# A change to a kernel

A Trainium2 kernel in Tile. Each change is traced through the code before it is run; then its result is given, and at the end why.

## The kernel

This version passes the check below.

~~~python
import math
from contextlib import ExitStack
import numpy as np
import concourse.bass as bass
import concourse.tile as tile
from concourse import mybir
from concourse.masks import make_causal_mask, make_identity
from concourse._compat import with_exitstack
F32 = mybir.dt.float32
U8 = mybir.dt.uint8
U32 = mybir.dt.uint32
AF = mybir.ActivationFunctionType
ALU = mybir.AluOpType
AX = mybir.AxisListType
P = 128
B, S, D = 32, 128, 128
DC = 96
NG = 4
G = B // NG
H, DH = 16, 8
E = 8
CLAMP = 10000.0
FLT_MAX = float(np.finfo(np.float32).max)
CAUSAL = -3.0e38
def rope_angles(n):
    inv = (1.0 / np.float32(10000.0) ** (np.arange(0, DH, 2, dtype=np.float32) / np.float32(DH))).astype(np.float32)
    ang = np.arange(n, dtype=np.float32)[:, None] * inv[None, :]
    return np.cos(ang).astype(np.float32), np.sin(ang).astype(np.float32)
def rope_by_position():
    c, s = rope_angles(S)
    c8, s8 = np.concatenate([c, c], axis=1), np.concatenate([-s, s], axis=1)
    return np.tile(c8, (1, 2 * H)), np.tile(s8, (1, 2 * H))
def rope_by_head():
    c, s = rope_angles(H)
    c8, s8 = np.stack([c, c], axis=-1).reshape(-1), np.stack([-s, s], axis=-1).reshape(-1)
    return np.tile(c8, 2), np.tile(s8, 2)
def constants():
    cos0, sin0 = rope_by_position()
    cos1, sin1 = rope_by_head()
    pairs = np.zeros((E, E // 2, P), np.float32)
    ones = np.zeros((E, E, P), np.float32)
    for e in range(E):
        pairs[e, e // 2, (e % 2) * 64 : (e % 2) * 64 + 64] = 1.0
        ones[e, e, :] = 1.0
    order = np.arange(E, 0, -1, dtype=np.float32)
    return {"cos0": cos0, "sin0": sin0, "cos1": cos1, "sin1": sin1, "pick_pair": pairs, "pick_one": ones, "order": order}
@with_exitstack
def decoder(ctx: ExitStack, tc: tile.TileContext, a: dict, out: bass.AP, stop: int = 6):
    nc = tc.nc
    PSUM = bass.MemoryType.PSUM
    cpool = ctx.enter_context(tc.tile_pool(name="const", bufs=1))
    xpool = ctx.enter_context(tc.tile_pool(name="resid", bufs=1))
    act = ctx.enter_context(tc.tile_pool(name="act", bufs=2))
    small = ctx.enter_context(tc.tile_pool(name="small", bufs=4))
    ps_s = ctx.enter_context(tc.tile_pool(name="ps_s", bufs=2, space=PSUM))
    ps_t = ctx.enter_context(tc.tile_pool(name="ps_t", bufs=2, space=PSUM))
    ps_a = ctx.enter_context(tc.tile_pool(name="ps_a", bufs=2, space=PSUM))
    ps_m = ctx.enter_context(tc.tile_pool(name="ps_m", bufs=2, space=PSUM))
    def bank(pool):
        return pool.tile([P, 512], F32, tag="bank", name="bank")
    def load(name, shape, src, dtype=F32, pool=cpool):
        t = pool.tile(shape, dtype, tag=name, name=name)
        nc.sync.dma_start(t, src)
        return t
    def load_row(name, n):
        return load(name + "_row", [P, n], a[name].partition_broadcast(P))
    X = []
    for g in range(G):
        X.append(xpool.tile([P, NG, D], F32, tag=f"x{g}", name=f"x{g}"))
    CTX = []
    for g in range(G):
        CTX.append(xpool.tile([P, NG, DC], F32, tag=f"c{g}", name=f"c{g}"))
    def load_x(g):
        nc.sync.dma_start(X[g], a["x"][g * NG : (g + 1) * NG].rearrange("b p d -> p b d"))
    load_x(0)
    w_qkv0 = load("w_qkv0", [D, 384], a["w_qkv0"])
    b_qkv0 = load_row("b_qkv0", 384)
    cos0 = load("cos0", [P, 256], a["cos0"])
    sin0 = load("sin0", [P, 256], a["sin0"])
    w_o0 = load("w_o0", [D, D], a["w_o0"])
    b_o0 = load_row("b_o0", D)
    for g in range(1, G):
        load_x(g)
    w_xq0 = load("w_xq0", [D, D], a["w_xq0"])
    w_xkv0 = load("w_xkv0", [DC, 256], a["w_xkv0"])
    b_xqkv0 = load_row("b_xqkv0", 384)
    w_xo0 = load("w_xo0", [D, D], a["w_xo0"])
    b_xo0 = load_row("b_xo0", D)
    for g in range(G):
        nc.sync.dma_start(CTX[g], a["ctx"][g * NG : (g + 1) * NG].rearrange("b p d -> p b d"))
    order = load_row("order", E)
    w_r0 = load("w_r0", [D, E], a["w_r0"])
    b_r0 = load_row("b_r0", E)
    pick_pair = load("pick_pair", [E, E // 2, P], a["pick_pair"])
    w_m1 = load("w_m1", [D, 5, P], a["w_m1"].rearrange("d (c f) -> d c f", f=P))
    w_m3 = load("w_m3", [D, 5, P], a["w_m3"].rearrange("d (c f) -> d c f", f=P))
    w_m2 = load("w_m2", [P, 5, D], a["w_m2"].rearrange("(c p) d -> p c d", p=P))
    w_qkv1 = load("w_qkv1", [D, 384], a["w_qkv1"])
    b_qkv1 = load_row("b_qkv1", 384)
    cos1 = load_row("cos1", 256)
    sin1 = load_row("sin1", 256)
    w_o1 = load("w_o1", [D, D], a["w_o1"])
    b_o1 = load_row("b_o1", D)
    w_lat = load("w_lat", [D, 384], a["w_lat"])
    w_ctx = load("w_ctx", [DC, 256], a["w_ctx"])
    g_lx = load_row("g_lx", DC)
    b_lx = load_row("b_lx", DC)
    g_ll = load_row("g_ll", D)
    b_ll = load_row("b_ll", D)
    g_qk = load_row("g_qk", 384)
    w_xo1 = load("w_xo1", [D, D], a["w_xo1"])
    b_xo1 = load_row("b_xo1", D)
    keep = load("keep", [P, B * S], a["keep"].partition_broadcast(P), U8)
    w_r1 = load("w_r1", [D, E], a["w_r1"])
    b_r1 = load_row("b_r1", E)
    pick_one = load("pick_one", [E, E, P], a["pick_one"])
    b_f1 = load("b_f1", [P, E * 4], a["b_f1"])
    b_f2 = load("b_f2", [E, D], a["b_f2"])
    ident = cpool.tile([P, P], F32, tag="ident", name="ident")
    make_identity(nc, ident)
    causal = cpool.tile([P, P], F32, tag="causal", name="causal")
    make_causal_mask(nc, causal, CAUSAL)
    half = cpool.tile([P, 24], F32, tag="half", name="half")
    nc.gpsimd.memset(half, 0.5)
    mhalf = cpool.tile([P, NG], F32, tag="mhalf", name="mhalf")
    nc.gpsimd.memset(mhalf, -0.5)
    ones = cpool.tile([P, P], F32, tag="ones", name="ones")
    nc.gpsimd.memset(ones, 1.0)
    share = cpool.tile([P, P], F32, tag="share", name="share")
    nc.gpsimd.memset(share, 1.0 / S)
    QP, VT = [], []
    for r in range(2):
        qp = cpool.tile([P, 2, H, 32], F32, tag=f"qp{r}", name=f"qp{r}")
        nc.gpsimd.memset(qp, 0.0)
        QP.append(qp)
    for r in range(3):
        vt = cpool.tile([P, H, 32], F32, tag=f"vt{r}", name=f"vt{r}")
        nc.gpsimd.memset(vt, 0.0)
        nc.gpsimd.memset(vt[:, :, DH], 1.0)
        VT.append(vt)
    turn = [0]
    def evacuate(dst, src):
        turn[0] ^= 1
        if turn[0]:
            nc.scalar.copy(dst, src)
        else:
            nc.vector.tensor_copy(dst, src)
    def wide(t, shape, axis):
        return t.unsqueeze(axis).to_broadcast(shape)
    def layernorm(src, dst, d):
        st = small.tile([P, NG, 6], F32, tag="ln_st", name="ln_st")
        mv = small.tile([P, NG, 2], F32, tag="ln_mv", name="ln_mv")
        for i in range(NG):
            nc.vector.bn_stats(st[:, i, :], src[:, i, :])
            nc.vector.bn_aggr(mv[:, i, :], st[:, i, :])
        rs = small.tile([P, NG], F32, tag="ln_rs", name="ln_rs")
        nc.gpsimd.tensor_scalar(rs, mv[:, :, 1], 1e-5, None, ALU.add)
        nc.gpsimd.tensor_tensor(rs, rs, mhalf, ALU.pow)
        for i in range(NG):
            nc.vector.tensor_scalar(
                dst[:, i, :], src[:, i, :], mv[:, i, 0:1], rs[:, i : i + 1], ALU.subtract, ALU.mult
            )
    def transposed(src, d, tag):
        ps = bank(ps_m)
        for i in range(NG):
            nc.tensor.transpose(ps[:d, i * P : (i + 1) * P], src[:, i, :], ident)
        t = act.tile([d, NG * P], F32, tag=tag, name=tag)
        evacuate(t, ps[:d, :])
        return t
    def normed(g):
        xn = act.tile([P, NG, D], F32, tag="xn", name="xn")
        layernorm(X[g], xn, D)
        return xn
    def add_bias(g, row):
        nc.gpsimd.tensor_tensor(X[g], X[g], wide(row, [P, NG, D], 1), ALU.add)
    def project_out(on, w, xs, ps):
        nc.tensor.transpose(ps[:, :P], on, ident)
        oT = act.tile([D, P], F32, tag="oT", name="oT")
        nc.scalar.copy(oT, ps[:, :P])
        nc.tensor.matmul(ps[:, P : 2 * P], oT, w, start=True, stop=True)
        nc.vector.tensor_tensor(xs, ps[:, P : 2 * P], xs, ALU.add)
    def heads_to_partitions(qp, scale=None):
        qkT = act.tile([P, 2, 4, P], F32, tag="qkT", name="qkT")
        for s in range(2):
            ps = bank(ps_m)
            for n in range(4):
                nc.tensor.transpose(ps[:, n * P : (n + 1) * P], qp[:, s, 4 * n : 4 * n + 4, :].rearrange("p h w -> p (h w)"), ident)
            dst = qkT[:, s].rearrange("p n t -> p (n t)")
            if s == 0 and scale is not None:
                nc.scalar.activation(dst, ps, AF.Copy, scale=scale)
            else:
                nc.scalar.copy(dst, ps)
        return qkT
    def scores(st, j, mode, scale=1.0, nan_sums=None):
        qkT = st["qkT"]
        s3 = bank(ps_s).rearrange("p (n k) -> p n k", k=P)
        rows = slice(32 * j, 32 * j + DH)
        for n in range(4):
            nc.tensor.matmul(s3[:, n, :], qkT[rows, 0, n, :], qkT[rows, 1, n, :], start=True, stop=True)
        e = act.tile([P, 4, P], F32, tag="e", name="e", bufs=4)
        ef = e.rearrange("p n k -> p (n k)")
        mx = small.tile([P, 4], F32, tag="mx", name="mx")
        if mode == "causal":
            nc.vector.tensor_tensor(e, s3, wide(causal, [P, 4, P], 1), ALU.add)
            nc.vector.tensor_reduce(mx, e, AX.X, ALU.max)
            nc.gpsimd.tensor_tensor(e, e, wide(mx, [P, 4, P], 2), ALU.subtract)
        else:
            nc.vector.tensor_reduce(mx, s3, AX.X, ALU.max)
            if mode == "clip":
                nc.vector.tensor_scalar(mx, mx, CLAMP, -CLAMP, ALU.min, ALU.max)
            nc.vector.tensor_tensor(e, s3, wide(mx, [P, 4, P], 2), ALU.subtract)
        if mode == "clip":
            nc.scalar.activation(ef, ef, AF.Exp, accum_out=nan_sums[:, j : j + 1])
            low = small.tile([P, 4], F32, tag="low", name="low")
            nc.gpsimd.tensor_scalar(low, mx, -1.0, -CLAMP, ALU.mult, ALU.add)
            nc.scalar.activation(low, low, AF.Exp)
            nc.vector.scalar_tensor_tensor(e, e, 1.0, wide(low, [P, 4, P], 2), ALU.min, ALU.max)
        else:
            nc.scalar.activation(ef, ef, AF.Exp, scale=scale)
        st["e"][j] = e
    def values(st, j):
        e, vt = st["e"].pop(j), st["vt"]
        if j == 0:
            st["av"] = bank(ps_a)
        tp = bank(ps_t)
        for n in range(4):
            nc.tensor.transpose(tp[:, n * P : (n + 1) * P], e[:, n, :], ident)
        eT = act.tile([P, 4, P], F32, tag="eT", name="eT", bufs=3)
        nc.scalar.copy(eT.rearrange("p n k -> p (n k)"), tp)
        for n in range(4):
            nc.tensor.matmul(
                st["av"][32 * n : 32 * n + 32, j * P : (j + 1) * P], vt[:, 4 * n + j, :], eT[:, n, :], start=True, stop=True
            )
    def weighed(st, on):
        sums = act.tile([P, 4 * P], F32, tag="sums", name="sums")
        nc.scalar.copy(sums, st["av"])
        ps = bank(ps_a)
        for j in range(4):
            nc.tensor.transpose(ps[:, j * P : (j + 1) * P], sums[:, j * P : (j + 1) * P], ident)
        by_head = ps.rearrange("p (j n w) -> p n j w", n=4, w=32)
        rz = small.tile([P, 4, 4], F32, tag="rz", name="rz")
        nc.vector.reciprocal(rz, by_head[:, :, :, DH])
        for n in range(4):
            nc.vector.tensor_tensor(
                on[:, 4 * n : 4 * n + 4, :], by_head[:, n, :, :DH], wide(rz[:, n, :], [P, 4, DH], 2), ALU.mult
            )
        return ps
    def pipelined(steps, front, first, second, tail):
        todo = [(r, j) for r in range(B) for j in range(steps)]
        lag = 2
        states = {0: front(0)}
        def later(r, j):
            second(states[r], j)
            if j == steps - 1:
                tail(states.pop(r))
        for n, (r, j) in enumerate(todo):
            first(states[r], j)
            if j == min(1, steps - 1) and r + 1 < B:
                states[r + 1] = front(r + 1)
            if n >= lag:
                later(*todo[n - lag])
        for rj in todo[-lag:]:
            later(*rj)
    def grouped(prepare):
        made = {}
        def of(r):
            g, i = divmod(r, NG)
            if g not in made:
                made[g] = prepare(g)
            if i == 2 and g + 1 < G:
                made[g + 1] = prepare(g + 1)
            return made[g]
        return of
    def self_attention(w_qkv, b_qkv, cos, sin, interleaved, w_o, b_o, mode):
        def prepare(g):
            xT = transposed(normed(g), D, "xT")
            add_bias(g, b_o)
            return xT
        group = grouped(prepare)
        def front(r):
            i = r % NG
            xT = group(r)
            ps = bank(ps_m)
            nc.tensor.matmul(ps[:, :384], xT[:, i * P : (i + 1) * P], w_qkv, start=True, stop=True)
            qk = act.tile([P, 256], F32, tag="qk", name="qk")
            nc.vector.tensor_tensor(qk, ps[:, :256], b_qkv[:, :256], ALU.add)
            vt = VT[r % 3]
            nc.vector.tensor_tensor(
                vt[:, :, :DH],
                ps[:, 256:384].rearrange("p (h d) -> p h d", d=DH),
                b_qkv[:, 256:].rearrange("p (h d) -> p h d", d=DH),
                ALU.add,
            )
            t1 = act.tile([P, 256], F32, tag="t1", name="t1")
            t2 = act.tile([P, 256], F32, tag="t2", name="t2")
            nc.vector.tensor_tensor(t1, qk, cos, ALU.mult)
            split = "p (h u) -> p u h" if interleaved else "p (h u d) -> p u h d"
            sizes = {"u": 2} if interleaved else {"u": 2, "d": DH // 2}
            q3, n3, t3 = (t.rearrange(split, **sizes) for t in (qk, sin, t2))
            for u in range(2):
                nc.gpsimd.tensor_tensor(t3[:, u], q3[:, 1 - u], n3[:, u], ALU.mult)
            qp = QP[r % 2]
            nc.vector.tensor_tensor(
                qp.rearrange("p s h w -> p (s h) w")[:, :, :DH],
                t1.rearrange("p (h d) -> p h d", d=DH),
                t2.rearrange("p (h d) -> p h d", d=DH),
                ALU.add,
            )
            return {"r": r, "qkT": heads_to_partitions(qp), "vt": vt, "e": {}}
        def tail(st):
            g, i = divmod(st["r"], NG)
            on = act.tile([P, H, DH], F32, tag="on", name="on")
            ps = weighed(st, on)
            project_out(on.rearrange("p h d -> p (h d)"), w_o, X[g][:, i, :], ps)
        pipelined(4, front, lambda st, j: scores(st, j, mode, scale=1.0 / math.sqrt(DH)), values, tail)
    def cross_attention_16():
        with tc.tile_pool(name="xatt", bufs=1) as hold:
            nan_sums = hold.tile([P, B * 4], F32, tag="nan", name="nan_sums")
            ON = [hold.tile([P, NG, D], F32, tag=f"on{g}", name=f"on{g}") for g in range(G)]
            VM = [hold.tile([P, NG, D], F32, tag=f"vm{g}", name=f"vm{g}") for g in range(G)]
            def prepare(g):
                xT = transposed(normed(g), D, "xT")
                cT = transposed(CTX[g], DC, "cT")
                add_bias(g, b_xo0)
                return xT, cT
            group = grouped(prepare)
            def front(r):
                i = r % NG
                xT, cT = group(r)
                ps = bank(ps_m)
                nc.tensor.matmul(ps[:, :128], xT[:, i * P : (i + 1) * P], w_xq0, start=True, stop=True)
                nc.tensor.matmul(ps[:, 128:384], cT[:, i * P : (i + 1) * P], w_xkv0, start=True, stop=True)
                qp, vt = QP[r % 2], VT[r % 3]
                nc.vector.tensor_tensor(
                    qp.rearrange("p s h w -> p (s h) w")[:, :, :DH],
                    ps[:, :256].rearrange("p (h d) -> p h d", d=DH),
                    b_xqkv0[:, :256].rearrange("p (h d) -> p h d", d=DH),
                    ALU.add,
                )
                nc.vector.tensor_tensor(
                    vt[:, :, :DH],
                    ps[:, 256:384].rearrange("p (h d) -> p h d", d=DH),
                    b_xqkv0[:, 256:].rearrange("p (h d) -> p h d", d=DH),
                    ALU.add,
                )
                return {"r": r, "qkT": heads_to_partitions(qp, scale=DH**-0.5), "vt": vt, "e": {}}
            def first(st, j):
                scores(st, j, "clip", nan_sums=nan_sums[:, 4 * st["r"] : 4 * st["r"] + 4])
            def tail(st):
                g, i = divmod(st["r"], NG)
                pv = weighed(st, ON[g][:, i, :].rearrange("p (h d) -> p h d", d=DH))[:, :D]
                nc.tensor.matmul(pv, share, st["vt"][:, :, :DH], start=True, stop=True)
                nc.scalar.copy(VM[g][:, i, :], pv)
            pipelined(4, front, first, values, tail)
            odd = hold.tile([P, B * 4], F32, tag="odd", name="odd")
            nc.vector.tensor_tensor(odd, nan_sums, nan_sums, ALU.not_equal)
            odd1 = hold.tile([P, 1], F32, tag="odd1", name="odd1")
            nc.vector.tensor_reduce(odd1, odd, AX.X, ALU.max)
            pf = bank(ps_m)
            nc.tensor.matmul(pf[:, :1], ones, odd1, start=True, stop=True)
            flag = hold.tile([P, 1], F32, tag="flag", name="flag")
            nc.vector.tensor_copy(flag, pf[:, :1])
            for g in range(G):
                nc.vector.copy_predicated(
                    ON[g].rearrange("p b d -> p (b d)"),
                    flag.bitcast(U32).to_broadcast([P, NG * D]),
                    VM[g].rearrange("p b d -> p (b d)"),
                )
                for i in range(NG):
                    project_out(ON[g][:, i, :], w_xo0, X[g][:, i, :], bank(ps_a))
    def first_greatest(src, mask):
        m = small.tile([P, NG], F32, tag="fg_m", name="fg_m")
        nc.vector.tensor_reduce(m, src, AX.X, ALU.max)
        nc.vector.tensor_tensor(mask, src, wide(m, [P, NG, E], 2), ALU.is_equal)
        nc.vector.tensor_tensor(mask, mask, wide(order, [P, NG, E], 1), ALU.mult)
        w = small.tile([P, NG], F32, tag="fg_w", name="fg_w")
        nc.vector.tensor_reduce(w, mask, AX.X, ALU.max)
        nc.vector.tensor_tensor(mask, mask, wide(w, [P, NG, E], 2), ALU.is_equal)
        return m
    def routed(xT, w_r, b_r, over_probabilities):
        ps = bank(ps_m)
        p3 = ps[:, : NG * E].rearrange("p (b e) -> p b e", e=E)
        for i in range(NG):
            nc.tensor.matmul(p3[:, i, :], xT[:, i * P : (i + 1) * P], w_r, start=True, stop=True)
        def t(tag):
            return small.tile([P, NG, E], F32, tag=tag, name=tag)
        l, e, m1, m2, l2 = t("rt_l"), t("rt_e"), t("rt_m1"), t("rt_m2"), t("rt_l2")
        total = small.tile([P, NG], F32, tag="rt_t", name="rt_t")
        nc.vector.tensor_tensor(l, p3, wide(b_r, [P, NG, E], 1), ALU.add)
        if over_probabilities:
            top = small.tile([P, NG], F32, tag="rt_top", name="rt_top")
            nc.vector.tensor_reduce(top, l, AX.X, ALU.max)
            nc.vector.tensor_tensor(l, l, wide(top, [P, NG, E], 2), ALU.subtract)
            nc.scalar.activation(e, l, AF.Exp)
            nc.vector.tensor_reduce(total, e, AX.X, ALU.add)
            nc.vector.reciprocal(total, total)
            nc.vector.tensor_tensor(e, e, wide(total, [P, NG, E], 2), ALU.mult)
            first_greatest(e, m1)
            nc.vector.scalar_tensor_tensor(l2, m1, -4.0, e, ALU.mult, ALU.add)
            first_greatest(l2, m2)
        else:
            top = first_greatest(l, m1)
            nc.vector.tensor_tensor(e, l, wide(top, [P, NG, E], 2), ALU.subtract)
            nc.scalar.activation(e, e, AF.Exp)
            nc.vector.scalar_tensor_tensor(l2, m1, CAUSAL, l, ALU.mult, ALU.add)
            first_greatest(l2, m2)
        nc.vector.tensor_tensor(m1, m1, m2, ALU.add)
        nc.vector.tensor_tensor(e, e, m1, ALU.mult)
        nc.vector.tensor_reduce(total, e, AX.X, ALU.add)
        nc.vector.reciprocal(total, total)
        nc.vector.tensor_tensor(e, e, wide(total, [P, NG, E], 2), ALU.mult)
        pt = bank(ps_m)
        for i in range(NG):
            nc.tensor.transpose(pt[:E, i * P : (i + 1) * P], e[:, i, :], ident)
        gT = act.tile([E, NG * P], F32, tag="gT", name="gT")
        nc.scalar.copy(gT, pt[:E, :])
        return gT
    def gated_experts():
        with tc.tile_pool(name="moe0", bufs=2) as hp:
            for g in range(G):
                xn = normed(g)
                xT = transposed(xn, D, "xT")
                gT = routed(xT, w_r0, b_r0, False)
                hT = []
                for c in range(5):
                    p1, p3 = bank(ps_s), bank(ps_t)
                    nc.tensor.matmul(p1, w_m1[:, c, :], xT, start=True, stop=True)
                    nc.tensor.matmul(p3, w_m3[:, c, :], xT, start=True, stop=True)
                    h = hp.tile([P, NG * P], F32, tag=f"h{c}", name=f"h{c}")
                    nc.scalar.activation(h, p1, AF.Silu)
                    nc.vector.tensor_tensor(h, p3, h, ALU.mult)
                    if c < 4:
                        pg = bank(ps_m)
                        nc.tensor.matmul(pg, pick_pair[:, c, :], gT, start=True, stop=True)
                        nc.vector.tensor_tensor(h, pg, h, ALU.mult)
                    hT.append(h)
                po = bank(ps_a)
                for i in range(NG):
                    for c in range(5):
                        nc.tensor.matmul(
                            po[:, i * P : (i + 1) * P], hT[c][:, i * P : (i + 1) * P], w_m2[:, c, :],
                            start=(c == 0), stop=(c == 4),
                        )
                xf = X[g].rearrange("p b d -> p (b d)")
                nc.vector.tensor_tensor(xf, po, xf, ALU.add)
    def latent_attention():
        HL, DL = 2, 64
        with tc.tile_pool(name="lat", bufs=2) as lp:
            def prepare(g):
                xn = normed(g)
                lat = lp.tile([P, NG, D], F32, tag="lat", name="lat", bufs=1)
                layernorm(xn, lat, D)
                nc.gpsimd.tensor_tensor(lat, lat, wide(g_ll, [P, NG, D], 1), ALU.mult)
                nc.gpsimd.tensor_tensor(lat, lat, wide(b_ll, [P, NG, D], 1), ALU.add)
                cn = lp.tile([P, NG, DC], F32, tag="cn", name="cn", bufs=1)
                layernorm(CTX[g], cn, DC)
                nc.gpsimd.tensor_tensor(cn, cn, wide(g_lx, [P, NG, DC], 1), ALU.mult)
                nc.gpsimd.tensor_tensor(cn, cn, wide(b_lx, [P, NG, DC], 1), ALU.add)
                add_bias(g, b_xo1)
                lT = transposed(lat, D, "xT")
                cT = transposed(cn, DC, "cT")
                qk = lp.tile([P, NG, 3, D], F32, tag="lqk", name="lqk")
                v = lp.tile([P, NG, 2, HL, DL + 1], F32, tag="lv", name="lv")
                nc.gpsimd.memset(v[:, :, :, :, DL : DL + 1].rearrange("p b c h w -> p (b c h w)"), 1.0)
                for i in range(NG):
                    pl, pc = bank(ps_m), bank(ps_m)
                    nc.tensor.matmul(pl[:, :384], lT[:, i * P : (i + 1) * P], w_lat, start=True, stop=True)
                    nc.tensor.matmul(pc[:, :256], cT[:, i * P : (i + 1) * P], w_ctx, start=True, stop=True)
                    nc.scalar.copy(qk[:, i, 0, :], pl[:, :128])
                    nc.scalar.copy(qk[:, i, 2, :], pl[:, 128:256])
                    nc.scalar.copy(v[:, i, 1, :, :DL], pl[:, 256:384].rearrange("p (h d) -> p h d", d=DL))
                    nc.vector.tensor_copy(qk[:, i, 1, :], pc[:, :128])
                    nc.vector.tensor_copy(v[:, i, 0, :, :DL], pc[:, 128:256].rearrange("p (h d) -> p h d", d=DL))
                sq = lp.tile([P, NG, 3, D], F32, tag="lsq", name="lsq", bufs=1)
                nc.gpsimd.tensor_tensor(sq, qk, qk, ALU.mult)
                nrm = small.tile([P, NG * 6], F32, tag="nrm", name="nrm")
                nc.vector.tensor_reduce(nrm, sq.rearrange("p b s (h d) -> p (b s h) d", d=DL), AX.X, ALU.add)
                nc.gpsimd.tensor_tensor(nrm, nrm, half, ALU.pow)
                nc.vector.tensor_scalar(nrm, nrm, DL**-0.5, 1e-8, ALU.mult, ALU.max)
                nc.vector.reciprocal(nrm, nrm)
                q3 = qk.rearrange("p b s (h d) -> p (b s h) d", d=DL)
                nc.vector.tensor_tensor(q3, q3, wide(nrm, [P, NG * 6, DL], 2), ALU.mult)
                qf = qk.rearrange("p b s d -> p b (s d)")
                nc.gpsimd.tensor_tensor(qf, qf, wide(g_qk, [P, NG, 384], 1), ALU.mult)
                return qk, v
            group = grouped(prepare)
            def front(r):
                i = r % NG
                qk, v = group(r)
                pt = bank(ps_m)
                for s in range(3):
                    nc.tensor.transpose(pt[:, s * P : (s + 1) * P], qk[:, i, s, :], ident)
                qkT = act.tile([P, 384], F32, tag="lqkT", name="lqkT", bufs=3)
                nc.scalar.activation(qkT[:, :P], pt[:, :P], AF.Copy, scale=DL**-0.5)
                nc.scalar.copy(qkT[:, P:], pt[:, P:384])
                e = act.tile([P, HL, 2 * P], F32, tag="e", name="le", bufs=4)
                nc.gpsimd.memset(e[:, :, :P], -FLT_MAX)
                return {"r": r, "qkT": qkT, "v": v[:, i], "e": e}
            def first(st, _):
                r, qkT, e = st["r"], st["qkT"], st["e"]
                for h in range(HL):
                    sc = bank(ps_s)
                    rows = slice(DL * h, DL * h + DL)
                    nc.tensor.matmul(sc[:, : 2 * P], qkT[rows, :P], qkT[rows, P:], start=True, stop=True)
                    nc.vector.copy_predicated(e[:, h, :P], keep[:, r * S : (r + 1) * S], sc[:, :P])
                    nc.vector.tensor_copy(e[:, h, P:], sc[:, P : 2 * P])
                mx = small.tile([P, HL], F32, tag="lmx", name="lmx")
                nc.vector.tensor_reduce(mx, e, AX.X, ALU.max, negate=True)
                for h in range(HL):
                    nc.scalar.activation(e[:, h, :], e[:, h, :], AF.Exp, bias=mx[:, h : h + 1])
            def second(st, _):
                e, v = st["e"], st["v"]
                tp = bank(ps_t)
                for h in range(HL):
                    for c in range(2):
                        n = 2 * h + c
                        nc.tensor.transpose(tp[:, n * P : (n + 1) * P], e[:, h, c * P : (c + 1) * P], ident)
                eT = act.tile([P, 4, P], F32, tag="eT", name="eT", bufs=3)
                nc.scalar.copy(eT.rearrange("p n k -> p (n k)"), tp)
                st["av"] = bank(ps_a)
                avh = st["av"][:, : HL * (DL + 1)].rearrange("p (h w) -> p h w", w=DL + 1)
                for h in range(HL):
                    for c in range(2):
                        nc.tensor.matmul(avh[:, h, :], eT[:, 2 * h + c, :], v[:, c, h, :], start=(c == 0), stop=(c == 1))
            def tail(st):
                g, i = divmod(st["r"], NG)
                avh = st["av"][:, : HL * (DL + 1)].rearrange("p (h w) -> p h w", w=DL + 1)
                rz = small.tile([P, HL], F32, tag="lrz", name="lrz")
                nc.vector.reciprocal(rz, avh[:, :, DL])
                on = act.tile([P, HL, DL], F32, tag="on", name="on")
                nc.vector.tensor_tensor(on, avh[:, :, :DL], wide(rz, [P, HL, DL], 2), ALU.mult)
                project_out(on.rearrange("p h d -> p (h d)"), w_xo1, X[g][:, i, :], st["av"][:, 2 * P :])
            pipelined(1, front, first, second, tail)
    def store(g):
        nc.sync.dma_start(out[g * NG : (g + 1) * NG].rearrange("b p d -> p b d"), X[g])
    def relu_experts(w_f1, w_f2):
        with tc.tile_pool(name="moe1", bufs=4) as hp:
            for g in range(G):
                xn = normed(g)
                xT = transposed(xn, D, "xT")
                gT = routed(xT, w_r1, b_r1, True)
                po = bank(ps_a)
                nc.tensor.matmul(po, b_f2, gT, start=True, stop=False)
                for e in range(E):
                    pg = bank(ps_t)
                    nc.tensor.matmul(pg, pick_one[:, e, :], gT, start=True, stop=True)
                    for c in range(4):
                        n = 4 * e + c
                        ph = bank(ps_s)
                        nc.tensor.matmul(ph, w_f1[:, e, c * P : (c + 1) * P], xT, start=True, stop=True)
                        h = hp.tile([P, NG * P], F32, tag="fh", name="fh")
                        nc.scalar.activation(h, ph, AF.Relu, bias=b_f1[:, n : n + 1])
                        nc.vector.tensor_tensor(h, pg, h, ALU.mult)
                        nc.tensor.matmul(po, w_f2[:, n, :], h, start=False, stop=(n == 4 * E - 1))
                yT = hp.tile([D, NG * P], F32, tag="yT", name="yT", bufs=2)
                nc.scalar.copy(yT, po)
                py = bank(ps_m)
                for i in range(NG):
                    nc.tensor.transpose(py[:, i * P : (i + 1) * P], yT[:, i * P : (i + 1) * P], ident)
                xf = X[g].rearrange("p b d -> p (b d)")
                nc.vector.tensor_tensor(xf, py, xf, ALU.add)
                store(g)
    if stop > 0:
        self_attention(w_qkv0, b_qkv0, cos0, sin0, False, w_o0, b_o0, "plain")
    if stop > 1:
        cross_attention_16()
    wpool = ctx.enter_context(tc.tile_pool(name="experts", bufs=1))
    w_f1 = load("w_f1", [D, E, 512], a["w_f1"].rearrange("e h f -> h e f"), pool=wpool)
    w_f2 = load("w_f2", [P, E * 4, D], a["w_f2"].rearrange("e (c p) h -> p (e c) h", p=P), pool=wpool)
    if stop > 2:
        gated_experts()
    if stop > 3:
        self_attention(w_qkv1, b_qkv1, cos1, sin1, True, w_o1, b_o1, "causal")
    if stop > 4:
        latent_attention()
    if stop > 5:
        relu_experts(w_f1, w_f2)
    else:
        for g in range(G):
            store(g)
def laid_out(i):
    c = np.concatenate
    def wide(*ws):
        return c(ws, axis=1)
    wkv, wlkv = i["L1_xattn_Wkv"], i["L1_xattn_Wlkv"]
    qn, kn = i["L1_xattn_qn_g"], i["L1_xattn_kn_g"]
    arrays = {
        "x": i["x"],
        "ctx": i["ctx_768"],
        "keep": i["mask_BxS2_bk0"].view(np.uint8).reshape(B * S),
        "w_qkv0": wide(i["L0_attn_Wq"].T, i["L0_attn_Wk"].T, i["L0_attn_Wv"].T),
        "b_qkv0": c([i["L0_attn_bq"], i["L0_attn_bk"], i["L0_attn_bv"]]),
        "w_o0": i["L0_attn_Wo"].T,
        "b_o0": i["L0_attn_bo"],
        "w_xq0": i["L0_xattn_Wq"],
        "w_xkv0": wide(i["L0_xattn_Wk"], i["L0_xattn_Wv"]),
        "b_xqkv0": c([i["L0_xattn_bq"], i["L0_xattn_bk"], i["L0_xattn_bv"]]),
        "w_xo0": i["L0_xattn_Wo"],
        "b_xo0": i["L0_xattn_bo"],
        "w_r0": i["L0_ffn_router_w"],
        "b_r0": i["L0_ffn_router_b"],
        "w_m1": wide(i["L0_ffn_routed_w1"].transpose(1, 0, 2).reshape(D, 512), i["L0_ffn_shared_w1"].transpose(1, 0, 2).reshape(D, 128)),
        "w_m3": wide(i["L0_ffn_routed_w3"].transpose(1, 0, 2).reshape(D, 512), i["L0_ffn_shared_w3"].transpose(1, 0, 2).reshape(D, 128)),
        "w_m2": c([i["L0_ffn_routed_w2"].reshape(512, D), i["L0_ffn_shared_w2"].reshape(128, D)]),
        "w_qkv1": i["L1_attn_W_attn"],
        "b_qkv1": i["L1_attn_b_attn"],
        "w_o1": i["L1_attn_W_proj"],
        "b_o1": i["L1_attn_b_proj"],
        "w_lat": wide(i["L1_xattn_Wq"].T, wlkv.T),
        "w_ctx": wkv.T,
        "g_lx": i["L1_xattn_ln_x_g"],
        "b_lx": i["L1_xattn_ln_x_b"],
        "g_ll": i["L1_xattn_ln_l_g"],
        "b_ll": i["L1_xattn_ln_l_b"],
        "g_qk": c([qn, qn, kn, kn, kn, kn]),
        "w_xo1": i["L1_xattn_Wo"].T,
        "b_xo1": i["L1_xattn_bo"],
        "w_r1": i["L1_ffn_router_w"],
        "b_r1": i["L1_ffn_router_b"],
        "w_f1": i["L1_ffn_w1"],
        "b_f1": i["L1_ffn_b1"].reshape(E * 4, P).T,
        "w_f2": i["L1_ffn_w2"],
        "b_f2": i["L1_ffn_b2"],
    }
    arrays.update(constants())
    return {k: np.ascontiguousarray(v) for k, v in arrays.items()}
def kernel(**inputs):
    import concourse.bacc as bacc
    from concourse.bass_utils import run_bass_kernel_spmd
    arrays = laid_out({k: np.asarray(v) for k, v in inputs.items()})
    nc = bacc.Bacc("TRN2", target_bir_lowering=False, num_devices=1)
    aps = {
        k: nc.dram_tensor(f"in_{k}", v.shape, mybir.dt.from_np(v.dtype), kind="ExternalInput").ap()
        for k, v in arrays.items()
    }
    out = nc.dram_tensor("out_x", (B, S, D), F32, kind="ExternalOutput").ap()
    with tile.TileContext(nc) as tc:
        decoder(tc, aps, out)
    r = run_bass_kernel_spmd(nc, [{f"in_{k}": v for k, v in arrays.items()}], core_ids=[0])
    return r.results[0]["out_x"]
~~~

## The check

Each version is built for the chip and then run in the instruction-level simulator with its race detector on. The run must end, and the outputs must be finite and agree with the reference within bounds. A version can fail by a data race, a semaphore race, a deadlock, NaN or inf, wrong values, a read of memory that it has not written, or a refusal by the build. The simulator fills memory that was never written with NaN and refuses most reads of bytes that still belong to an earlier tile. Tile gives a tile its slot at its first write; tiles of one tag take their slots in the order in which the code first writes them, while other ready work may be reordered; a deadlock over slots is found when the kernel is built. The race detector takes semaphore waits and drains, with what follows from them, as order. Queue order serves between TensorE's matmuls and transposes, except in the row-tile case below; on another engine it does not order a compute instruction's write after an earlier compute instruction's read, whatever the distance. It also counts as data races, when nothing orders them, two engines on one PSUM bank and 32-partition quadrant, reads included; two matmuls from different row tiles of one tiling mode into one bank and quadrant; and two Pool instructions in which different Q7 cores both read or both write the same 16 partitions, the cores being counted from each operand's start partition. A wait on an engine's compute instruction covers its earlier compute instructions. Most reads of SBUF or PSUM bytes last written under another tensor's name are refused, padding included.

## Change 1, to the kernel above

~~~diff
--- before.py
+++ after.py
@@ -45,7 +45,7 @@
     order = np.arange(E, 0, -1, dtype=np.float32)
     return {"cos0": cos0, "sin0": sin0, "cos1": cos1, "sin1": sin1, "pick_pair": pairs, "pick_one": ones, "order": order}
 @with_exitstack
-def decoder(ctx: ExitStack, tc: tile.TileContext, a: dict, out: bass.AP, stop: int = 6):
+def decoder(ctx: ExitStack, tc: tile.TileContext, a: dict, out: bass.AP):
     nc = tc.nc
     PSUM = bass.MemoryType.PSUM
     cpool = ctx.enter_context(tc.tile_pool(name="const", bufs=1))
@@ -191,7 +191,7 @@
             else:
                 nc.scalar.copy(dst, ps)
         return qkT
-    def scores(st, j, mode, scale=1.0, nan_sums=None):
+    def scores(st, j, mode, scale=1.0, scratch=None, nan_sums=None):
         qkT = st["qkT"]
         s3 = bank(ps_s).rearrange("p (n k) -> p n k", k=P)
         rows = slice(32 * j, 32 * j + DH)
@@ -210,13 +210,12 @@
                 nc.vector.tensor_scalar(mx, mx, CLAMP, -CLAMP, ALU.min, ALU.max)
             nc.vector.tensor_tensor(e, s3, wide(mx, [P, 4, P], 2), ALU.subtract)
         if mode == "clip":
-            nc.scalar.activation(ef, ef, AF.Exp, accum_out=nan_sums[:, j : j + 1])
+            size = scratch.tile([P, 4 * P], F32, tag="size", name="size", bufs=2)
+            nc.scalar.activation(size, ef, AF.Abs, accum_out=nan_sums[:, j : j + 1])
             low = small.tile([P, 4], F32, tag="low", name="low")
             nc.gpsimd.tensor_scalar(low, mx, -1.0, -CLAMP, ALU.mult, ALU.add)
-            nc.scalar.activation(low, low, AF.Exp)
-            nc.vector.scalar_tensor_tensor(e, e, 1.0, wide(low, [P, 4, P], 2), ALU.min, ALU.max)
-        else:
-            nc.scalar.activation(ef, ef, AF.Exp, scale=scale)
+            nc.vector.scalar_tensor_tensor(e, e, 0.0, wide(low, [P, 4, P], 2), ALU.min, ALU.max)
+        nc.scalar.activation(ef, ef, AF.Exp, scale=scale)
         st["e"][j] = e
     def values(st, j):
         e, vt = st["e"].pop(j), st["vt"]
@@ -345,7 +344,7 @@
                 )
                 return {"r": r, "qkT": heads_to_partitions(qp, scale=DH**-0.5), "vt": vt, "e": {}}
             def first(st, j):
-                scores(st, j, "clip", nan_sums=nan_sums[:, 4 * st["r"] : 4 * st["r"] + 4])
+                scores(st, j, "clip", scratch=hold, nan_sums=nan_sums[:, 4 * st["r"] : 4 * st["r"] + 4])
             def tail(st):
                 g, i = divmod(st["r"], NG)
                 pv = weighed(st, ON[g][:, i, :].rearrange("p (h d) -> p h d", d=DH))[:, :D]
@@ -560,24 +559,15 @@
                 xf = X[g].rearrange("p b d -> p (b d)")
                 nc.vector.tensor_tensor(xf, py, xf, ALU.add)
                 store(g)
-    if stop > 0:
-        self_attention(w_qkv0, b_qkv0, cos0, sin0, False, w_o0, b_o0, "plain")
-    if stop > 1:
-        cross_attention_16()
+    self_attention(w_qkv0, b_qkv0, cos0, sin0, False, w_o0, b_o0, "plain")
+    cross_attention_16()
     wpool = ctx.enter_context(tc.tile_pool(name="experts", bufs=1))
     w_f1 = load("w_f1", [D, E, 512], a["w_f1"].rearrange("e h f -> h e f"), pool=wpool)
     w_f2 = load("w_f2", [P, E * 4, D], a["w_f2"].rearrange("e (c p) h -> p (e c) h", p=P), pool=wpool)
-    if stop > 2:
-        gated_experts()
-    if stop > 3:
-        self_attention(w_qkv1, b_qkv1, cos1, sin1, True, w_o1, b_o1, "causal")
-    if stop > 4:
-        latent_attention()
-    if stop > 5:
-        relu_experts(w_f1, w_f2)
-    else:
-        for g in range(G):
-            store(g)
+    gated_experts()
+    self_attention(w_qkv1, b_qkv1, cos1, sin1, True, w_o1, b_o1, "causal")
+    latent_attention()
+    relu_experts(w_f1, w_f2)
 def laid_out(i):
     c = np.concatenate
     def wide(*ws):
@@ -587,7 +577,7 @@
     arrays = {
         "x": i["x"],
         "ctx": i["ctx_768"],
-        "keep": i["mask_BxS2_bk0"].view(np.uint8).reshape(B * S),
+        "keep": i["mask_BxS2_bk0"].reshape(B * S),
         "w_qkv0": wide(i["L0_attn_Wq"].T, i["L0_attn_Wk"].T, i["L0_attn_Wv"].T),
         "b_qkv0": c([i["L0_attn_bq"], i["L0_attn_bk"], i["L0_attn_bv"]]),
         "w_o0": i["L0_attn_Wo"].T,
~~~

### Trace

1. The hunks, in order.
 - `decoder` loses the parameter `stop`.
 - `scores` gains `scratch=None` before `nan_sums`.
 - In the clip branch, the in-place `Exp` with `accum_out` becomes `Abs` into a new tile `size` (pool `hold`, [128, 512] F32, `bufs=2`). The `Exp` of `low` goes. The clamp becomes `min 0.0, max low`. One `Exp` with `scale=scale` now serves all modes.
 - `first` in `cross_attention_16` passes `scratch=hold`.
 - The `if stop > n` tests go, and with them the else-branch that stored every group.
 - `keep` loses `.view(np.uint8)`.

2. `stop`. The call is `decoder(tc, aps, out)`, so stop was 6. All six tests were true and the else-branch never ran. The six calls remain in the same order, with the `experts` pool still opened between the second and third. `store(g)` remains in `relu_experts` for g = 0 to 7. The instruction stream from this hunk is the same.

3. Signature. Does the new positional place shift an argument? `self_attention` calls `scores(st, j, mode, scale=1.0 / math.sqrt(DH))` and `first` uses `scratch=hold, nan_sums=...`. All are keywords, so nothing shifts. In plain and causal modes `scratch` stays None and is touched only under `mode == "clip"`.

4. Scale. For plain and causal the removed else-line was `nc.scalar.activation(ef, ef, AF.Exp, scale=scale)`, and the unconditional line is identical. For clip the default is 1.0. The factor DH**-0.5 was already applied in `heads_to_partitions(qp, scale=DH**-0.5)`, so it is applied once.

5. Arithmetic of the clamp. With m = clamp(max, -10000, 10000), `e` = s - m. Old: min(exp(s-m), 1), then max with exp(-10000-m). New: exp(max(min(s-m, 0), -10000-m)). Exp is monotone and exp(0) = 1, so the two agree.
 - Row with max 3 and s = 1: e = -2, low = -10003, result exp(-2), both ways.
 - s = 20000: m = 10000, e = 10000. Old: inf cut to 1. New: cut to 0, then 1.
 - m = -10000 with s = -20000: low = 0, e = -10000, result 1 both ways.
 The operand order of `scalar_tensor_tensor(e, e, 0.0, low, ALU.min, ALU.max)` is (e min 0.0) max low, as required. The largest exponent argument is 0, so Exp cannot overflow. The row maximum still gives a sum of at least about 1, so `reciprocal` is safe.

6. The NaN flag. `nan_sums[:, j]` was the sum of exp(e) and is now the sum of |e| over 512 elements. A NaN in e makes either sum NaN. Could a finite case become NaN? All terms of |e| are non-negative, so no inf minus inf arises. At worst the sum is inf, and `not_equal` of inf with itself is 0. For finite ordinary scores the sum is finite. The sum is taken before the clamp, so a min or max that drops NaN cannot hide it. `accum_out` columns: r = 0 uses 0..3, r = 16 uses 64..67, r = 31 uses 124..127. All 128 columns of [P, B*4] are written before `odd` reads them.

7. Legality of `Abs`. The Trainium skill's page on ScalarE lists abs among the filler functions held in every table set, so no set switch is added beside Exp. Input, output and accumulator are fp32 in SBUF. `size` is [128, 512] and `ef` is `p (n k)` = [128, 512], so shapes agree. `hold.tile(..., bufs=2)` overrides the pool count as `lp.tile(..., bufs=1)` does for another pool. Whether the simulator evaluates this enum name cannot be read here.

8. Ordering on `e` for one (r, j). DVE writes `e` from PSUM; ACT reads it (`Abs`); DVE rewrites it in place; ACT does `Exp` in place; then TensorE transposes it. The new hazard is the DVE rewrite after the ACT read. `ef` is a view of the tile `e`, so Tile records the read and makes the DVE write wait for ACT. Exp then waits for the DVE write. DVE `tensor_tensor` to DVE `scalar_tensor_tensor` is also covered, since ACT's wait on the first lies between them. No pair is left without a wait.

9. `low`. Its chain was DVE `mx` → Pool → ACT Exp → DVE. Now it is DVE `mx` → Pool → DVE. `low` is written in full by `tensor_scalar` on Pool and read once by DVE, under the same tile name. The removed ACT instruction takes its own waits with it, and the DVE read gains a wait on Pool from Tile. Both SBUF inputs of the DVE instruction start at partition 0, so the different-quadrant hang does not apply. One Pool instruction runs per step on [P, 4], with each core on its own 16 partitions.

10. Slots of `size`. Steps 0 and 1 take slots 0 and 1; step 2 reuses slot 0; the last step, 127, takes slot 1. Nothing reads the tile, so its release depends only on the `Abs` that wrote it. Could reuse stall? The release needs one finished ACT instruction and nothing later, so no cycle forms. Could it race? Both writes are ACT's; there is no reader, and Tile carries the release as the dependency. After the step, Exp n waits on DVE, which waited on Abs n, so Abs n is known to be complete. `e` keeps four slots with lag 2, unchanged.

11. Space, bytes per partition. Constants come to 58528; X and CTX to 28672; `act` to 55808; `small` to 4864; together 147872. `xatt` was 33856 (nan 512, ON and VM 16384 each, odd 512, two 32-byte tiles) and becomes 37952. The peak in that phase is 185824 against 208 KiB = 212992, so 27168 remain. The latent phase is the tighter one: 147872 + 32768 + 30336 = 210976, but it is unchanged, since `xatt` is closed before `experts` opens. Weight loads and later `h` tiles that land on the former `size` bytes are held by the release of `hold`, and they are fully written before being read.

12. `keep`. The old `.view(np.uint8).reshape(B * S)` gave 4096 elements, so the mask has one-byte items: bool, uint8 or int8. The DRAM tensor takes its dtype from `mybir.dt.from_np(v.dtype)`, while the SBUF tile is `U8`. If the mask arrives as uint8, the change is void. If it arrives as bool, the outcome depends on what `from_np` makes of bool: uint8 keeps the kernel the same, another type or a refusal stops the build, because `nc.sync.dma_start` cannot cast (the Trainium skill's DMA page gives casts to GpSimd alone). The input dtype and `from_np` are not printed, so this stays open as the one risk.

13. Weighing. The new dataflow is numerically the same, fits in memory and gains only dependencies that Tile tracks. The riskiest new access is DVE's in-place clamp of `e` after ACT's `Abs` read, closed by both going through the tile `e`. The remaining doubt is the build's acceptance of the mask's dtype, with a smaller one on `Abs` in the simulator. Neither is shown to fail, so the forecast is a pass; a failure would most likely be a build refusal.

Verdict before the run: it passes the check (chance of passing: 80 in 100).

### Result

The version passed the check.

## Why change 1 passed

A near version was refused by the build:

~~~text
ValueError: Not enough space for pool "lat" with 29.625 kb per partition, max_allocated=0 in MemoryType.SB. There was 27.4375 kb per partition left
  Pool allocated at kernel.py:447
  line 628, in kernel: decoder(tc, aps, out)
~~~

From that version to this one:

~~~diff
--- before.py
+++ after.py
@@ -192,5 +192,5 @@
                 nc.scalar.copy(dst, ps)
         return qkT
-    def scores(st, j, mode, scale=1.0, nan_sums=None):
+    def scores(st, j, mode, scale=1.0, scratch=None, nan_sums=None):
         qkT = st["qkT"]
         s3 = bank(ps_s).rearrange("p (n k) -> p n k", k=P)
@@ -211,5 +211,5 @@
             nc.vector.tensor_tensor(e, s3, wide(mx, [P, 4, P], 2), ALU.subtract)
         if mode == "clip":
-            size = act.tile([P, 4 * P], F32, tag="size", name="size")
+            size = scratch.tile([P, 4 * P], F32, tag="size", name="size", bufs=2)
             nc.scalar.activation(size, ef, AF.Abs, accum_out=nan_sums[:, j : j + 1])
             low = small.tile([P, 4], F32, tag="low", name="low")
@@ -345,5 +345,5 @@
                 return {"r": r, "qkT": heads_to_partitions(qp, scale=DH**-0.5), "vt": vt, "e": {}}
             def first(st, j):
-                scores(st, j, "clip", nan_sums=nan_sums[:, 4 * st["r"] : 4 * st["r"] + 4])
+                scores(st, j, "clip", scratch=hold, nan_sums=nan_sums[:, 4 * st["r"] : 4 * st["r"] + 4])
             def tail(st):
                 g, i = divmod(st["r"], NG)
~~~

It holds because `size` lives in `scratch`, which is `hold`, the pool opened by `with tc.tile_pool(name="xatt", bufs=1) as hold:` and closed before `experts` and `lat` are opened.

The rule comes from the message: a pool must fit in the bytes left when it is allocated. In the near version `size` was tagged in `act`, which is entered on `ctx` and stays open to the end. Two slots of 512 × 4 bytes cost 4096 bytes throughout, so `lat` found 27.4375 KiB (28096 bytes) and needed 29.625 KiB (30336), short by 2240.

Returning those 4096 bytes leaves 32192 for `lat`, 1856 to spare. In the cross-attention phase `xatt` grows from 33856 to 37952 and the total is 185824, well inside.

The values hold as well: exp is monotone and exp(0) = 1, so clamping to `0.0` and `low` before `Exp` equals clamping after it. `Abs` sums `e` before the clamp, so a NaN still reaches `nan_sums`. The in-place clamp after ACT's read is ordered through the tile `e`, which Tile tracks. Chip behaviour is not run.

The trace in hindsight. Step 11 decided it: it gives `lat` 30336 bytes, exactly the message's 29.625 KiB, and notes that `xatt` is closed first. Its tile sums recount correctly.

Its limit is false: "208 KiB = 212992, so 27168 remain". The message implies 180640 + 4096 + 28096 = 212832, so 27008 remain in the cross-attention phase and 1856 in `lat`. The Trainium skill's SBUF page says only about 208 KiB.

The pass settles step 12's doubt over the mask's dtype and step 7's over `Abs` in the simulator. Step 12 rested on the unprinted input dtype and `from_np`.

To carry over. When a change adds a scratch tile, check which pool holds it and from when until when that pool stays open, then sum in bytes the tightest phase in which that pool is open, taking the limit from a message where one is given.
